# A change to a kernel

A Trainium2 kernel in raw Bass. Each change is traced through the code before it is run; then its result is given, and at the end why.

## The inputs

From the reference program:

~~~python
kernel_name = 'mk_flamingo_gated_d1_seqx_r4_8085e8'
~~~

The reference program's inputs, by name, type and shape:

~~~text
x: float32 [32, 100, 512]
ctx_1024: float32 [32, 361, 256]
g_xattn: float32 [1]
g_ffn: float32 [1]
L0_xattn_Wq: float32 [512, 2048]
L0_xattn_Wk: float32 [256, 2048]
L0_xattn_Wv: float32 [256, 2048]
L0_xattn_Wo: float32 [2048, 512]
L0_xattn_gq: float32 [128]
L0_xattn_gk: float32 [128]
L0_ffn_w_gate: float32 [2048, 512]
L0_ffn_w_up: float32 [2048, 512]
L0_ffn_w_down: float32 [512, 2048]
~~~

## The kernel

This version passes the check below. Parts that the changes do not touch are left out, as marked.

~~~python
import concourse.bass as bass
from concourse import mybir
from contextlib import ExitStack
F32 = mybir.dt.float32
BF16 = mybir.dt.bfloat16
ALU = mybir.AluOpType
ACT = mybir.ActivationFunctionType
AX_X = mybir.AxisListType.X
EPS = 1e-5
ROUND = 1.5 * 2.0 ** 23
QMAX = 127.0
def started(value):
    return not isinstance(value, int) or value > 0
# ... lines 14 to 17 left out
def attention_block(nc, x, ctx, g_xattn, wq, wk, wv, wo, gq, gk, x1):
    B, SQ, DM = x.shape
    _, SK, DC = ctx.shape
    D = gq.shape[0]
    INNER = wq.shape[1]
    H = INNER // D
    P = 128
    PAIRS = B // 2
    QT = 2 * SQ
    G = 4
    NG = H // G
    UNITS = 2 * NG
    CM = DM // P
    CC = DC // P
    KVT = -(-SK // P)
    KV = [min(P, SK - t * P) for t in range(KVT)]
    SKP = SK + SK % 2
    NT = DM // P
    ctx_rows = ctx.rearrange("b s d -> (b s) d")
    x_rows = x.rearrange("b s d -> (b s) d")
    def shared_uses(prefetch):
# ... lines 39 to 53 stand in the diff
                  + [("q", NG, h) for h in range(G)] + [("qss", NG)])
    AT_FIRST = {k: n for n, k in enumerate(first_uses)}
# ... lines 56 to 59 left out
    def use(i, key):
        if isinstance(i, int) and i < 0:
            return AT_FIRST[key], AT_FIRST[key] % 2
        last = isinstance(i, int) and i == PAIRS - 1
        k = (AT_LAST if last else AT_LOOP)[key] + len(first_uses)
        return i * USES + k, k % 2
    with ExitStack() as stack:
        def sb(name, shape, dt):
            return stack.enter_context(nc.sbuf_tensor(name, shape, dt))
        def sem(name):
            return stack.enter_context(nc.semaphore(name))
        wk_hi, wk_lo = sb("wk_hi", [P, CC, INNER], BF16), sb("wk_lo", [P, CC, INNER], BF16)
        wq_hi, wq_lo = sb("wq_hi", [P, CM, INNER], BF16), sb("wq_lo", [P, CM, INNER], BF16)
        wv_hi, wv_lo = sb("wv_hi", [P, CC, INNER], BF16), sb("wv_lo", [P, CC, INNER], BF16)
        wo_hi, wo_lo = sb("wo_hi", [P, H, DM], BF16), sb("wo_lo", [P, H, DM], BF16)
        work = sb("work", [P, 2 * INNER], F32)
        stage = work[:, :].rearrange("p (s n) -> p s n", s=2)
        khat = work[:, 0:2 * KVT * G * D].rearrange("p (u t n) -> p u t n", u=2, t=KVT)
        ksq = work[:, 2 * KVT * G * D:2 * KVT * G * D + 2 * G * D].rearrange("p (s n) -> p s n", s=2)
        assert 2 * KVT * G * D + 2 * G * D <= 2 * INNER
        ctx_raw = sb("ctx_raw", [P, 2, KVT, DC], F32)
        nat_hi, nat_lo = sb("nat_hi", [P, 2, KVT, DC], BF16), sb("nat_lo", [P, 2, KVT, DC], BF16)
        ctxT_hi, ctxT_lo = sb("ctxT_hi", [P, 2, CC, SKP], BF16), sb("ctxT_lo", [P, 2, CC, SKP], BF16)
        xin = sb("xin", [SQ, 2, DM], F32)
        xT_hi, xT_lo = sb("xT_hi", [P, CM, QT], BF16), sb("xT_lo", [P, CM, QT], BF16)
# ... lines 85 to 91 stand in the diff
        yT = sb("yT", [P, NT, QT], F32)
        xres = sb("xres", [SQ, 2, DM], F32)
        ident, ones = sb("ident", [P, P], F32), sb("ones", [P, 2], F32)
        minus_half = sb("minus_half", [P, 8], F32)
        g_row = sb("g_row", [P, 3], F32)
        gqk, gate = sb("gqk", [P, 1], F32), sb("gate", [P, 1], F32)
# ... lines 98 to 104 stand in the diff
            return stack.enter_context(nc.psum_tensor(name, [P, 512], F32))
        keys_ps = [bank(f"keys_ps{n}") for n in range(2)]
        turn_ps = [bank(f"turn_ps{n}") for n in range(2)]
        score_ps = [bank(f"score_ps{n}") for n in range(2)]
# ... lines 109 to 112 left out
        consts_ready, ident_zero, small_in = sem("consts_ready"), sem("ident_zero"), sem("small_in")
# ... lines 114 to 122 left out
        kvar_done, krs_done, khat_done = sem("kvar_done"), sem("krs_done"), sem("khat_done")
        turned, turn_hi, turn_lo = sem("turned"), sem("turn_hi"), sem("turn_lo")
        scored, nmax_done, nbias_done = sem("scored"), sem("nmax_done"), sem("nbias_done")
        exp_done, rden_done, prob_done = sem("exp_done"), sem("rden_done"), sem("prob_done")
        shared_done, shared_free = sem("shared_done"), sem("shared_free")
        ctxT_hi_done, xT_hi_done, u_hi_done = sem("ctxT_hi_done"), sem("xT_hi_done"), sem("u_hi_done")
        q_hi_done, q_sq_done, o_hi_done = sem("q_hi_done"), sem("q_sq_done"), sem("o_hi_done")
        qvar_done, qrs_done = sem("qvar_done"), sem("qrs_done")
# ... lines 131 to 142 left out
        def _(sp):
# ... lines 144 to 156 left out
            def store(i, b):
                sp.wait_ge(shared_free, use(i, ("yt", b))[0] + 1)
# ... lines 159 to 168 left out
            with sp.Fori(0, PAIRS - 1) as i:
                for b in range(2):
                    sp.wait_ge(ctxT_hi_done, (i * 2 + b + 1) * CC)
# ... lines 172 to 180 left out
            for b in range(2):
                store(PAIRS - 1, b)
            for b in range(2):
                sp.wait_ge(x1_out[b], PAIRS * 16)
        @block.tensor
        def _(eng):
            pe = nc.tensor
# ... lines 188 to 194 stand in the diff
                out = keys_ps[(KVT * u + t) % 2][0:KV[t], :]
                for c in range(CC):
                    cols = slice(t * P, t * P + KV[t])
                    last = product(pe, out, ctxT_hi[:, b, c, cols], ctxT_lo[:, b, c, cols],
                                   wk_hi[:, c, hg * 512:(hg + 1) * 512], wk_lo[:, c, hg * 512:(hg + 1) * 512],
                                   c == 0, c == CC - 1)
                last.then_inc(keys_done, 1)
            def turn_keys(i, u, h):
                n = i * (2 * G * UNITS) + (2 * G * u + h)
                if h == 0:
                    eng.wait_ge(khat_done, i * (UNITS * KVT) + KVT * (u + 1))
                if started(n - 1):
                    eng.wait_ge(turn_lo, n - 1)
                for t in range(KVT):
                    last = pe.transpose(turn_ps[h % 2][:, t * P:t * P + KV[t]],
# ... lines 210 to 216 stand in the diff
                qs = slice(b * SQ, (b + 1) * SQ)
                product(pe, score_ps[h % 2][0:SQ, 0:SK], qT_hi[:, h, qs], qT_lo[:, h, qs],
                        kT_hi[:, h, 0:SK], kT_lo[:, h, 0:SK], True, True).then_inc(scored, 1)
            def turn_probs(i, u, h):
                eng.wait_ge(prob_done, i * (UNITS * G) + (G * u + h + 1))
# ... lines 222 to 228 stand in the diff
                if c == 0:
                    eng.wait_ge(nat_ready, i * 2 + b + 1)
                    eng.wait_ge(turn_lo, i * (2 * G * UNITS) + (2 * G * u + 2 * G))
                n, k = use(i, ("u", u, c))
                if started(n - 1):
                    eng.wait_ge(shared_free, n - 1)
                for t in range(KVT):
                    cols, rows = slice(c * P, (c + 1) * P), slice(0, KV[t])
                    last = product(pe, shared_ps[k][:, 0:G * SQ], nat_hi[rows, b, t, cols], nat_lo[rows, b, t, cols],
                                   pT_hi[rows, t, :], pT_lo[rows, t, :], t == 0, t == KVT - 1)
                last.then_inc(shared_done, 1)
            def turn_ctx(i, b):
                for c in range(CC):
                    n, k = use(i, ("ctx", b, c))
                    if c == 0:
                        eng.wait_ge(ctx_in[b], (i + 2) * 32)
                    if started(n - 1):
                        eng.wait_ge(shared_free, n - 1)
                    for t in range(KVT):
                        last = pe.transpose(shared_ps[k][:, t * P:t * P + KV[t]],
                                            ctx_raw[0:KV[t], b, t, c * P:(c + 1) * P], ident[0:KV[t], 0:KV[t]])
                    last.then_inc(shared_done, 1)
            def turn_x(i, b):
                n, k = use(i, ("x", b))
                eng.wait_ge(xhat_ready, (i + 1) * 2 + b + 1)
                if started(n - 1):
                    eng.wait_ge(shared_free, n - 1)
                for c in range(CM):
                    last = pe.transpose(shared_ps[k][:, c * SQ:(c + 1) * SQ],
                                        xin[:, b, c * P:(c + 1) * P], ident[0:SQ, 0:SQ])
                last.then_inc(shared_done, 1)
            def queries(i, hg):
                w = hg % NG
                for h in range(G):
                    n, k = use(i, ("q", hg, h))
                    if hg == NG and h == 0:
                        eng.wait_ge(shared_free, use(i, ("x", 1))[0] + 1)
                    if started(n - 1):
                        eng.wait_ge(shared_free, n - 1)
                    cols = slice((w * G + h) * D, (w * G + h + 1) * D)
                    for c in range(CM):
# ... lines 270 to 279 stand in the diff
                                         qsq[:, h, b * SQ:(b + 1) * SQ], ones[:, 0:1], start=True, stop=True)
                last.then_inc(shared_done, 1)
            def heads_out(i, hg):
                for h in range(G):
                    n, k = use(i, ("o", hg, h))
                    if h == 0:
                        eng.wait_ge(shared_free, use(i, ("u", 2 * hg + 1, CC - 1))[0] + 1)
                    if started(n - 1):
                        eng.wait_ge(shared_free, n - 1)
                    cols = slice((hg * G + h) * D, (hg * G + h + 1) * D)
                    for c in range(CC):
                        last = product(pe, shared_ps[k][:, 0:QT], wv_hi[:, c, cols], wv_lo[:, c, cols],
                                       uT_hi[:, c, h, :], uT_lo[:, c, h, :], c == 0, c == CC - 1)
                    last.then_inc(shared_done, 1)
            def project(i):
                for m in range(NT):
                    n, k = use(i, ("y", m))
                    if started(n - 1):
                        eng.wait_ge(shared_free, n - 1)
                    for h in range(H):
                        if m == 0 and h == H - 1:
                            eng.wait_ge(shared_free, use(i, ("o", NG - 1, G - 1))[0] + 1)
                        last = product(pe, shared_ps[k][:, 0:QT], wo_hi[:, h, m * P:(m + 1) * P],
                                       wo_lo[:, h, m * P:(m + 1) * P], oT_hi[:, h, :], oT_lo[:, h, :],
                                       h == 0, h == H - 1)
                    last.then_inc(shared_done, 1)
                for b in range(2):
                    n, k = use(i, ("yt", b))
                    eng.wait_ge(shared_free, use(i, ("y", NT - 1))[0] + 1)
                    if started(n - 1):
                        eng.wait_ge(shared_free, n - 1)
                    for m in range(NT):
                        last = pe.transpose(shared_ps[k][0:SQ, m * P:(m + 1) * P],
                                            yT[:, m, b * SQ:(b + 1) * SQ], ident[:, :])
# ... lines 314 to 354 stand in the diff
        @block.scalar
        def _(eng):
            act = nc.scalar
            def copy(out, in_):
                return act.activation(out, in_, ACT.Copy)
            def square_keys(i, u, t):
                n = i * (UNITS * KVT) + (KVT * u + t)
                k = (KVT * u + t) % 2
                eng.wait_ge(keys_done, n + 1)
                act.activation(ksq[0:KV[t], k, :], keys_ps[k][0:KV[t], :], ACT.Square).then_inc(ksq_done, 1)
            def turn_keys_hi(i, u, h):
                eng.wait_ge(turned, i * (2 * G * UNITS) + (2 * G * u + h + 1))
                copy(kT_hi[:, h, 0:SK], turn_ps[h % 2][:, 0:SK]).then_inc(turn_hi, 1)
            def turn_probs_hi(i, u, h):
                eng.wait_ge(turned, i * (2 * G * UNITS) + (2 * G * u + G + h + 1))
# ... lines 370 to 384 stand in the diff
                eng.wait_ge(shared_done, n + 1)
                copy(uT_hi[:, c, :, (u % 2) * SQ:(u % 2 + 1) * SQ],
                     shared_ps[k][:, 0:G * SQ].rearrange("p (h q) -> p h q", h=G)).then_inc(u_hi_done, 1)
            def turn_ctx_hi(i, b):
                for c in range(CC):
                    n, k = use(i, ("ctx", b, c))
                    eng.wait_ge(shared_done, n + 1)
                    copy(ctxT_hi[:, b, c, 0:SK], shared_ps[k][:, 0:SK]).then_inc(ctxT_hi_done, 1)
# ... lines 393 to 397 left out
            def queries_hi(i, hg):
                for h in range(G):
                    n, k = use(i, ("q", hg, h))
                    eng.wait_ge(shared_done, n + 1)
                    act.activation(qsq[:, h, :], shared_ps[k][:, 0:QT], ACT.Square).then_inc(q_sq_done, 1)
                    act.activation(qT_hi[:, h, :], shared_ps[k][:, 0:QT], ACT.Copy,
                                   scale=gqk[:, 0:1]).then_inc(q_hi_done, 1)
            def heads_out_hi(i, hg):
                for h in range(G):
                    n, k = use(i, ("o", hg, h))
                    eng.wait_ge(shared_done, n + 1)
# ... lines 409 to 441 stand in the diff
            for n, (src, hi, lo) in enumerate(pieces):
# ... lines 443 to 454 stand in the diff
        @block.vector
        def _(eng):
# ... lines 457 to 459 left out
            def sum_keys(i, u, t):
                n = i * (UNITS * KVT) + (KVT * u + t)
                k = (KVT * u + t) % 2
                eng.wait_ge(ksq_done, n + 1)
                dve.tensor_reduce(kss[0:KV[t], k, :], ksq[0:KV[t], k, :].rearrange("p (h d) -> p h d", h=G),
                                  AX_X, ALU.add).then_inc(kss_done, 1)
            def scale_keys(i, u, t):
                n = i * (UNITS * KVT) + (KVT * u + t)
                k = (KVT * u + t) % 2
                eng.wait_ge(krs_done, n + 1)
                rs = krs[0:KV[t], k, :].unsqueeze(2).broadcast_to([KV[t], G, D])
                dve.tensor_tensor(khat[0:KV[t], u % 2, t, :].rearrange("p (h d) -> p h d", h=G),
                                  keys_ps[k][0:KV[t], :].rearrange("p (h d) -> p h d", h=G),
                                  rs, ALU.mult).then_inc(khat_done, 1)
            def turn_keys_lo(i, u, h):
                eng.wait_ge(turn_hi, i * (2 * G * UNITS) + (2 * G * u + h + 1))
                low(kT_lo[:, h, 0:SK], turn_ps[h % 2][:, 0:SK], kT_hi[:, h, 0:SK]).then_inc(turn_lo, 1)
            def turn_probs_lo(i, u, h):
                eng.wait_ge(turn_hi, i * (2 * G * UNITS) + (2 * G * u + G + h + 1))
                cols = slice(h * SQ, (h + 1) * SQ)
# ... lines 480 to 497 stand in the diff
                eng.wait_ge(u_hi_done, i * (UNITS * CC) + (u * CC + c + 1))
                cols = slice((u % 2) * SQ, (u % 2 + 1) * SQ)
                low(uT_lo[:, c, :, cols], shared_ps[k][:, 0:G * SQ].rearrange("p (h q) -> p h q", h=G),
                    uT_hi[:, c, :, cols]).then_inc(shared_free, 1)
            def turn_ctx_lo(i, b):
                for c in range(CC):
                    n, k = use(i, ("ctx", b, c))
                    eng.wait_ge(ctxT_hi_done, ((i + 1) * 2 + b) * CC + c + 1)
                    low(ctxT_lo[:, b, c, 0:SK], shared_ps[k][:, 0:SK],
                        ctxT_hi[:, b, c, 0:SK]).then_inc(shared_free, 1)
            def turn_x_lo(i, b):
# ... lines 509 to 511 left out
                low(xT_lo[:, :, cols], shared_ps[k][:, 0:CM * SQ].rearrange("p (c q) -> p c q", c=CM),
                    xT_hi[:, :, cols]).then_inc(shared_free, 1)
            def x_stats(i, b):
                eng.wait_ge(x_in[b], (i + 2) * 16)
                dve.bn_stats(ln_st[:, b, :], xin[:, b, :]).then_inc(ln_st_done, 1)
                eng.wait_ge(ln_st_done, (i + 1) * 2 + b + 1)
                eng.sem_inc(dve_passed, 1)
                dve.bn_aggr(ln_mv[:, b, :], ln_st[:, b, :]).then_inc(ln_mv_done, 1)
            def queries_lo(i, hg):
                for h in range(G):
                    n, k = use(i, ("q", hg, h))
                    eng.wait_ge(q_hi_done, (i * NG + hg) * G + h + 1)
# ... lines 524 to 529 stand in the diff
                                  ALU.add).then_inc(shared_free, 1)
            def heads_out_lo(i, hg):
                for h in range(G):
                    n, k = use(i, ("o", hg, h))
                    eng.wait_ge(o_hi_done, i * H + hg * G + h + 1)
                    low(oT_lo[:, hg * G + h, :], shared_ps[k][:, 0:QT],
                        oT_hi[:, hg * G + h, :]).then_inc(shared_free, 1)
            def residual(i):
                for m in range(NT):
                    n, k = use(i, ("y", m))
                    eng.wait_ge(shared_done, n + 1)
                    dve.tensor_copy(yT[:, m, :], shared_ps[k][:, 0:QT]).then_inc(shared_free, 1)
                for b in range(2):
# ... lines 543 to 545 left out
                    dve.scalar_tensor_tensor(out=xres[:, b, :], in0=shared_ps[k][0:SQ, :], scalar=gate[0:SQ, 0:1],
                                             in1=xres[:, b, :], op0=ALU.mult,
# ... lines 548 to 590 stand in the diff
            dve.tensor_tensor(gqk[:, :], g_row[:, 0:1], g_row[:, 1:2], ALU.mult).then_inc(gqk_ready, 1)
            turn_ctx_lo(-1, 0), turn_ctx_lo(-1, 1), turn_x_lo(-1, 0), turn_x_lo(-1, 1)
            for n, (src, hi, lo) in enumerate(pieces):
                eng.wait_ge(w_hi_done, n + 1)
# ... lines 595 to 607 stand in the diff
        @block.gpsimd
        def _(eng):
            pool = nc.gpsimd
            def key_scale(i, u, t):
                n = i * (UNITS * KVT) + (KVT * u + t)
                k = (KVT * u + t) % 2
                eng.wait_ge(kss_done, n + 1)
                eng.sem_inc(pool_passed, 1)
                pool.tensor_scalar(kvar[0:KV[t], k, :], kss[0:KV[t], k, :], 1.0 / D, EPS,
                                   ALU.mult, ALU.add).then_inc(kvar_done, 1)
                eng.wait_ge(kvar_done, n + 1)
                pool.tensor_tensor(krs[0:KV[t], k, :], kvar[0:KV[t], k, :], minus_half[0:KV[t], 0:G],
                                   ALU.pow).then_inc(krs_done, 1)
# ... lines 621 to 627 stand in the diff
                eng.sem_inc(pool_passed, 1)
# ... lines 629 to 631 left out
                pool.tensor_tensor(ln_rstd[:, b:b + 1], ln_var[:, b:b + 1], minus_half[0:SQ, 0:1],
                                   ALU.pow).then_inc(ln_rstd_done, 1)
# ... lines 634 to 637 left out
            def split_ctx(i, b):
                eng.wait_ge(ctx_in[b], (i + 2) * 32)
                eng.sem_inc(pool_passed, 1)
                if not (isinstance(i, int) and i < 0):
                    eng.wait_ge(shared_done, use(i, ("u", UNITS - 2 + b, CC - 1))[0] + 1)
                    eng.sem_inc(pool_passed, 1)
                for part, (rows, tiles) in enumerate(((P, slice(0, KVT - 1)), (KV[-1], slice(KVT - 1, KVT)))):
# ... lines 645 to 647 left out
                    last = pool.tensor_tensor(nat_lo[0:rows, b, tiles, :], raw, nat_hi[0:rows, b, tiles, :],
                                              ALU.subtract)
# ... lines 650 to 678 stand in the diff
def ffn_block(nc, x1, g_ffn, w_gate, w_up, w_down, out):
    TOK, DM = x1.shape
    F = w_gate.shape[0]
    P = 128
    TILES = TOK // P
    CM, FT = DM // P, F // P
    CH = 512
# ... lines 686 to 691 left out
    with ExitStack() as stack:
        def sb(name, shape, dt):
            return stack.enter_context(nc.sbuf_tensor(name, shape, dt))
# ... lines 695 to 700 left out
        ident, ones = sb("ident2", [P, P], F32), sb("ones2", [P, P], F32)
        minus_half = sb("minus_half2", [P, 1], F32)
# ... lines 703 to 722 left out
        small_in, gate_ready, consts_ready, ident_zero = (
# ... lines 724 to 767 left out
        def _(eng):
            pool = nc.gpsimd
            pool.memset(ident[:, :], 0.0).then_inc(ident_zero, 1)
            pool.memset(ones[:, :], 1.0).then_inc(consts_ready, 1)
            pool.memset(minus_half[:, :], -0.5).then_inc(consts_ready, 1)
# ... lines 773 to 776 left out
            def layernorm(t, s):
                eng.wait_ge(mv_done, t + 1)
                eng.sem_inc(pool_passed, 1)
                pool.tensor_scalar(var[:, :], mv[:, 1:2], EPS, None, ALU.add).then_inc(var_done, 1)
                eng.wait_ge(var_done, t + 1)
                pool.tensor_tensor(rstd[:, :], var[:, :], minus_half[:, :], ALU.pow).then_inc(rstd_done, 1)
                eng.wait_ge(rstd_done, t + 1)
                eng.sem_inc(pool_passed, 1)
                pool.tensor_scalar(xin[:, s, :], xin[:, s, :], mv[:, 0:1], rstd[:, 0:1],
                                   ALU.subtract, ALU.mult).then_inc(xhat_done, 1)
# ... lines 787 to 792 left out
        def _(eng):
# ... lines 794 to 798 left out
            for w in range(3):
                eng.wait_ge(tern, w + 1)
                for a in range(CM if w < 2 else FT):
                    for o in range(0, FT if w < 2 else CM, OB):
                        if started(n - 1):
                            eng.wait_ge(w_ready, n - 1)
                        for k in range(OB):
                            last = pe.transpose(turn_ps[n % 2][:, k * P:(k + 1) * P],
# ... lines 807 to 907 left out
            def x_stats(t, s):
                eng.wait_ge(xin_in[s], (t - s) * 8 + 16)
                dve.bn_stats(st[:, :], xin[:, s, :]).then_inc(st_done, 1)
                eng.wait_ge(st_done, t + 1)
                eng.sem_inc(dve_passed, 1)
                dve.bn_aggr(mv[:, :], st[:, :]).then_inc(mv_done, 1)
# ... lines 914 to 986 left out
def build(nc, x, ctx, g_xattn, g_ffn, wq, wk, wv, wo, gq, gk, w_gate, w_up, w_down, out):
    B, SQ, DM = x.shape
# ... lines 989 to 1007 left out
~~~

## The check

Each version is built for the chip and then run in the instruction-level simulator with its race detector on. The run must end, and the outputs must be finite and agree with the reference within bounds. A version can fail by a data race, a semaphore race, a deadlock, NaN or inf, wrong values, a read of memory that it has not written, or a refusal by the build. The simulator fills memory that was never written with NaN and refuses most reads of bytes that still belong to an earlier tile.

## Change 1, to the kernel above

~~~diff
--- before.py
+++ after.py
@@ -39,15 +39,14 @@
         order = []
         for u in range(UNITS):
             order += [("u", u, c) for c in range(CC)]
+            if u % 2 == 0 and (u // 2 + 1 < NG or prefetch):
+                order += [("q", u // 2 + 1, h) for h in range(G)] + [("qss", u // 2 + 1)]
+            if u % 2 == 1:
+                order += [("o", u // 2, h) for h in range(G)]
+            if prefetch and u == UNITS - 4:
+                order += [("ctx", 0, c) for c in range(CC)]
             if prefetch and u == UNITS - 3:
-                order += [("ctx", 0, c) for c in range(CC)]
-            if prefetch and u == UNITS - 2:
                 order += [("ctx", 1, c) for c in range(CC)] + [("x", 0), ("x", 1)]
-            if u % 2 == 1:
-                hg = u // 2 + 1
-                if hg < NG or prefetch:
-                    order += [("q", hg, h) for h in range(G)] + [("qss", hg)]
-                order += [("o", hg - 1, h) for h in range(G)]
         order += [("y", n) for n in range(NT)] + [("yt", b) for b in range(2)]
         return order
     first_uses = ([("ctx", b, c) for b in range(2) for c in range(CC)] + [("x", 0), ("x", 1)]
@@ -85,7 +84,7 @@
         qT_hi, qT_lo = sb("qT_hi", [P, G, QT], BF16), sb("qT_lo", [P, G, QT], BF16)
         qsq = sb("qsq", [P, G, QT], F32)
         kT_hi, kT_lo = sb("kT_hi", [P, G, SKP], BF16), sb("kT_lo", [P, G, SKP], BF16)
-        prob = sb("prob", [SQ, G, KVT * P], F32)
+        prob = sb("prob", [SQ, 2, G, KVT * P], F32)
         pT_hi, pT_lo = sb("pT_hi", [P, KVT, G * SQ], BF16), sb("pT_lo", [P, KVT, G * SQ], BF16)
         uT_hi, uT_lo = sb("uT_hi", [P, CC, G, QT], BF16), sb("uT_lo", [P, CC, G, QT], BF16)
         oT_hi, oT_lo = sb("oT_hi", [P, H, QT], BF16), sb("oT_lo", [P, H, QT], BF16)
@@ -98,7 +97,7 @@
         ln_st, ln_mv = sb("ln_st", [SQ, 2, 6], F32), sb("ln_mv", [SQ, 2, 2], F32)
         ln_var, ln_rstd = sb("ln_var", [SQ, 2], F32), sb("ln_rstd", [SQ, 2], F32)
         kss, kvar, krs = (sb(n, [P, 2, G], F32) for n in ("kss", "kvar", "krs"))
-        qvar, qrs = sb("qvar", [SQ, 2 * G], F32), sb("qrs", [SQ, 2 * G], F32)
+        qvar, qrs = sb("qvar", [SQ, 2 * G], F32), sb("qrs", [SQ, 2, 2 * G], F32)
         nmax, nbias = sb("nmax", [SQ, UNITS * G], F32), sb("nbias", [SQ, UNITS * G], F32)
         den, rden = sb("den", [SQ, UNITS * G], F32), sb("rden", [SQ, UNITS * G], F32)
         def bank(name):
@@ -188,7 +187,7 @@
             def keys(i, u, t):
                 v = u % UNITS
                 hg, b, n = v // 2, v % 2, i * (UNITS * KVT) + (KVT * u + t)
-                if u >= UNITS and t == 0:
+                if UNITS <= u < UNITS + 2 and t == 0:
                     eng.wait_ge(shared_free, use(i, ("ctx", b, CC - 1))[0] + 1)
                 if started(n - 1):
                     eng.wait_ge(khat_done, n - 1)
@@ -210,7 +209,7 @@
                                         khat[0:KV[t], u % 2, t, h * D:(h + 1) * D], ident[0:KV[t], 0:KV[t]])
                 last.then_inc(turned, 1)
             def scores(i, u, h):
-                hg, b = u // 2, u % 2
+                b = u % 2
                 eng.wait_ge(turn_lo, i * (2 * G * UNITS) + (2 * G * u + h + 1))
                 if h >= 2:
                     eng.wait_ge(exp_done, i * (UNITS * G) + (G * u + h - 1))
@@ -222,7 +221,7 @@
                 eng.wait_ge(turn_lo, i * (2 * G * UNITS) + (2 * G * u + G + h - 1))
                 for t in range(KVT):
                     last = pe.transpose(turn_ps[h % 2][:, t * SQ:(t + 1) * SQ],
-                                        prob[:, h, t * P:(t + 1) * P], ident[0:SQ, 0:SQ])
+                                        prob[:, u % 2, h, t * P:(t + 1) * P], ident[0:SQ, 0:SQ])
                 last.then_inc(turned, 1)
             def mixed(i, u, c):
                 b = u % 2
@@ -270,10 +269,10 @@
                         last = product(pe, shared_ps[k][:, 0:QT], wq_hi[:, c, cols], wq_lo[:, c, cols],
                                        xT_hi[:, c, :], xT_lo[:, c, :], c == 0, c == CM - 1)
                     last.then_inc(shared_done, 1)
+            def query_squares(i, hg):
                 n, k = use(i, ("qss", hg))
                 eng.wait_ge(q_sq_done, (i * NG + hg + 1) * G)
-                if started(n - 1):
-                    eng.wait_ge(shared_free, n - 1)
+                eng.wait_ge(shared_free, n - 1)
                 for b in range(2):
                     for h in range(G):
                         last = pe.matmul(shared_ps[k][0:SQ, b * G + h:b * G + h + 1],
@@ -314,41 +313,51 @@
                     last.then_inc(shared_done, 1)
             def pair(i, last_pair):
                 for u in range(UNITS):
-                    ahead2, ahead1 = u + 2 < UNITS or not last_pair, u + 1 < UNITS or not last_pair
-                    scores(i, u, 0), scores(i, u, 1)
-                    if ahead2:
-                        keys(i, u + 2, 0)
-                    scores(i, u, 2), scores(i, u, 3)
-                    if ahead2:
-                        keys(i, u + 2, 1)
+                    ahead1, ahead2, ahead3 = (u + k < UNITS or not last_pair for k in (1, 2, 3))
+                    more_queries = u % 2 == 0 and (u // 2 + 1 < NG or not last_pair)
                     turn_probs(i, u, 0), turn_probs(i, u, 1)
-                    if ahead2:
-                        keys(i, u + 2, 2)
+                    if ahead3:
+                        keys(i, u + 3, 0)
                     turn_probs(i, u, 2), turn_probs(i, u, 3)
                     if ahead1:
-                        turn_keys(i, u + 1, 0), turn_keys(i, u + 1, 1)
+                        scores(i, u + 1, 0), scores(i, u + 1, 1)
+                    if ahead3:
+                        keys(i, u + 3, 1)
                     mixed(i, u, 0)
+                    if ahead2:
+                        turn_keys(i, u + 2, 0), turn_keys(i, u + 2, 1)
                     if ahead1:
-                        turn_keys(i, u + 1, 2), turn_keys(i, u + 1, 3)
+                        scores(i, u + 1, 2), scores(i, u + 1, 3)
                     mixed(i, u, 1)
+                    if more_queries:
+                        queries(i, u // 2 + 1)
+                    if ahead2:
+                        turn_keys(i, u + 2, 2), turn_keys(i, u + 2, 3)
+                    if ahead3:
+                        keys(i, u + 3, 2)
+                    if more_queries:
+                        query_squares(i, u // 2 + 1)
+                    if u % 2 == 1:
+                        heads_out(i, u // 2)
+                    if not last_pair and u == UNITS - 4:
+                        turn_ctx(i, 0)
                     if not last_pair and u == UNITS - 3:
-                        turn_ctx(i, 0)
-                    if not last_pair and u == UNITS - 2:
                         turn_ctx(i, 1), turn_x(i, 0), turn_x(i, 1)
-                    if u % 2 == 1:
-                        if u // 2 + 1 < NG or not last_pair:
-                            queries(i, u // 2 + 1)
-                        heads_out(i, u // 2)
                 project(i)
             eng.wait_ge(consts_ready, 4)
             turn_ctx(-1, 0), turn_ctx(-1, 1), turn_x(-1, 0), turn_x(-1, 1)
             eng.wait_ge(w_lo_done, len(pieces))
-            for u in range(UNITS, UNITS + 2):
+            for u in range(UNITS, UNITS + 3):
                 for t in range(KVT):
                     keys(-1, u, t)
-            queries(-1, NG)
+                if u == UNITS:
+                    queries(-1, NG), query_squares(-1, NG)
             for h in range(G):
                 turn_keys(-1, UNITS, h)
+            for h in range(G):
+                scores(-1, UNITS, h)
+            for h in range(G):
+                turn_keys(-1, UNITS + 1, h)
             with eng.Fori(0, PAIRS - 1) as i:
                 pair(i, False)
             pair(PAIRS - 1, True)
@@ -370,15 +379,16 @@
                 copy(pT_hi[:, :, h * SQ:(h + 1) * SQ],
                      turn_ps[h % 2][:, 0:KVT * SQ].rearrange("p (t q) -> p t q", t=KVT)).then_inc(turn_hi, 1)
             def softmax_exp(i, u, h):
-                col, r = G * u + h, (u % 2) * G + h
-                eng.wait_ge(nbias_done, i * (UNITS * G) + (col + 1))
-                act.activation(prob[:, h, 0:SK], score_ps[h % 2][0:SQ, 0:SK], ACT.Exp,
-                               bias=nbias[:, col:col + 1], scale=qrs[:, r:r + 1],
+                v = u % UNITS
+                col, r = G * v + h, (v % 2) * G + h
+                eng.wait_ge(nbias_done, i * (UNITS * G) + (G * u + h + 1))
+                act.activation(prob[:, v % 2, h, 0:SK], score_ps[h % 2][0:SQ, 0:SK], ACT.Exp,
+                               bias=nbias[:, col:col + 1], scale=qrs[:, v // 2 % 2, r:r + 1],
                                accum_out=den[:, col:col + 1]).then_inc(exp_done, 1)
             def normalise(i, u, h):
-                col = G * u + h
-                eng.wait_ge(rden_done, i * (UNITS * G) + (col + 1))
-                act.activation(prob[:, h, 0:SK], prob[:, h, 0:SK], ACT.Copy,
+                col = G * (u % UNITS) + h
+                eng.wait_ge(rden_done, i * (UNITS * G) + (G * u + h + 1))
+                act.activation(prob[:, u % 2, h, 0:SK], prob[:, u % 2, h, 0:SK], ACT.Copy,
                                scale=rden[:, col:col + 1]).then_inc(prob_done, 1)
             def mixed_hi(i, u, c):
                 n, k = use(i, ("u", u, c))
@@ -409,33 +419,38 @@
                     copy(oT_hi[:, hg * G + h, :], shared_ps[k][:, 0:QT]).then_inc(o_hi_done, 1)
             def pair(i, last_pair):
                 for u in range(UNITS):
-                    ahead2, ahead1 = u + 2 < UNITS or not last_pair, u + 1 < UNITS or not last_pair
-                    softmax_exp(i, u, 0), softmax_exp(i, u, 1)
-                    if ahead2:
-                        square_keys(i, u + 2, 0)
-                    normalise(i, u, 0), normalise(i, u, 1)
-                    softmax_exp(i, u, 2), softmax_exp(i, u, 3)
-                    if ahead2:
-                        square_keys(i, u + 2, 1)
-                    normalise(i, u, 2), normalise(i, u, 3)
+                    ahead1, ahead2, ahead3 = (u + k < UNITS or not last_pair for k in (1, 2, 3))
+                    more_queries = u % 2 == 0 and (u // 2 + 1 < NG or not last_pair)
                     turn_probs_hi(i, u, 0), turn_probs_hi(i, u, 1)
-                    if ahead2:
-                        square_keys(i, u + 2, 2)
+                    if ahead3:
+                        square_keys(i, u + 3, 0)
                     turn_probs_hi(i, u, 2), turn_probs_hi(i, u, 3)
                     if ahead1:
-                        turn_keys_hi(i, u + 1, 0), turn_keys_hi(i, u + 1, 1)
+                        softmax_exp(i, u + 1, 0), softmax_exp(i, u + 1, 1)
+                    if ahead3:
+                        square_keys(i, u + 3, 1)
+                    if ahead1:
+                        normalise(i, u + 1, 0), normalise(i, u + 1, 1)
                     mixed_hi(i, u, 0)
+                    if ahead2:
+                        turn_keys_hi(i, u + 2, 0), turn_keys_hi(i, u + 2, 1)
                     if ahead1:
-                        turn_keys_hi(i, u + 1, 2), turn_keys_hi(i, u + 1, 3)
+                        softmax_exp(i, u + 1, 2), softmax_exp(i, u + 1, 3)
                     mixed_hi(i, u, 1)
+                    if ahead1:
+                        normalise(i, u + 1, 2), normalise(i, u + 1, 3)
+                    if more_queries:
+                        queries_hi(i, u // 2 + 1)
+                    if ahead2:
+                        turn_keys_hi(i, u + 2, 2), turn_keys_hi(i, u + 2, 3)
+                    if ahead3:
+                        square_keys(i, u + 3, 2)
+                    if u % 2 == 1:
+                        heads_out_hi(i, u // 2)
+                    if not last_pair and u == UNITS - 4:
+                        turn_ctx_hi(i, 0)
                     if not last_pair and u == UNITS - 3:
-                        turn_ctx_hi(i, 0)
-                    if not last_pair and u == UNITS - 2:
                         turn_ctx_hi(i, 1), turn_x_hi(i, 0), turn_x_hi(i, 1)
-                    if u % 2 == 1:
-                        if u // 2 + 1 < NG or not last_pair:
-                            queries_hi(i, u // 2 + 1)
-                        heads_out_hi(i, u // 2)
             eng.wait_ge(small_in, 48)
             act.activation(gate[:, :], g_row[:, 2:3], ACT.Tanh).then_inc(gate_ready, 1)
             turn_ctx_hi(-1, 0), turn_ctx_hi(-1, 1), turn_x_hi(-1, 0), turn_x_hi(-1, 1)
@@ -443,12 +458,18 @@
                 eng.wait_ge(w_in[n % 2], 16 * (n // 2 + 1))
                 copy(hi, staged(n, hi)).then_inc(w_hi_done, 1)
             eng.wait_ge(gqk_ready, 1)
-            for u in range(UNITS, UNITS + 2):
+            for u in range(UNITS, UNITS + 3):
                 for t in range(KVT):
                     square_keys(-1, u, t)
-            queries_hi(-1, NG)
+                if u == UNITS:
+                    queries_hi(-1, NG)
             for h in range(G):
                 turn_keys_hi(-1, UNITS, h)
+            for h in range(G):
+                softmax_exp(-1, UNITS, h)
+                normalise(-1, UNITS, h)
+            for h in range(G):
+                turn_keys_hi(-1, UNITS + 1, h)
             with eng.Fori(0, PAIRS - 1) as i:
                 pair(i, False)
             pair(PAIRS - 1, True)
@@ -480,18 +501,19 @@
                 low(pT_lo[:, :, cols], turn_ps[h % 2][:, 0:KVT * SQ].rearrange("p (t q) -> p t q", t=KVT),
                     pT_hi[:, :, cols]).then_inc(turn_lo, 1)
             def row_max(i, u, h):
-                col, r = G * u + h, (u % 2) * G + h
+                v = u % UNITS
+                col, r, n = G * v + h, (v % 2) * G + h, i * (UNITS * G) + (G * u + h + 1)
                 if h == 0:
                     eng.wait_ge(qrs_done, i * NG + u // 2 + 1)
-                eng.wait_ge(scored, i * (UNITS * G) + (col + 1))
+                eng.wait_ge(scored, n)
                 dve.tensor_reduce(nmax[:, col:col + 1], score_ps[h % 2][0:SQ, 0:SK], AX_X, ALU.max,
                                   negate=True).then_inc(nmax_done, 1)
-                eng.wait_ge(nmax_done, i * (UNITS * G) + (col + 1))
-                dve.tensor_tensor(nbias[:, col:col + 1], nmax[:, col:col + 1], qrs[:, r:r + 1],
+                eng.wait_ge(nmax_done, n)
+                dve.tensor_tensor(nbias[:, col:col + 1], nmax[:, col:col + 1], qrs[:, v // 2 % 2, r:r + 1],
                                   ALU.mult).then_inc(nbias_done, 1)
             def row_sum(i, u, h):
-                col = G * u + h
-                eng.wait_ge(exp_done, i * (UNITS * G) + (col + 1))
+                col = G * (u % UNITS) + h
+                eng.wait_ge(exp_done, i * (UNITS * G) + (G * u + h + 1))
                 dve.reciprocal(rden[:, col:col + 1], den[:, col:col + 1]).then_inc(rden_done, 1)
             def mixed_lo(i, u, c):
                 n, k = use(i, ("u", u, c))
@@ -524,6 +546,7 @@
                     dve.scalar_tensor_tensor(out=qT_lo[:, h, :], in0=shared_ps[k][:, 0:QT], scalar=gqk[:, 0:1],
                                              in1=qT_hi[:, h, :], op0=ALU.mult,
                                              op1=ALU.subtract).then_inc(shared_free, 1)
+            def query_squares_out(i, hg):
                 n, k = use(i, ("qss", hg))
                 eng.wait_ge(shared_done, n + 1)
                 dve.tensor_scalar(qvar[:, :], shared_ps[k][0:SQ, 0:2 * G], D * EPS, None,
@@ -548,43 +571,48 @@
                                              op1=ALU.add).then_inc(shared_free, 1)
             def pair(i, last_pair):
                 for u in range(UNITS):
-                    ahead2, ahead1 = u + 2 < UNITS or not last_pair, u + 1 < UNITS or not last_pair
-                    row_max(i, u, 0), row_max(i, u, 1)
-                    row_sum(i, u, 0), row_sum(i, u, 1)
+                    ahead1, ahead2, ahead3 = (u + k < UNITS or not last_pair for k in (1, 2, 3))
+                    more_queries = u % 2 == 0 and (u // 2 + 1 < NG or not last_pair)
+                    turn_probs_lo(i, u, 0), turn_probs_lo(i, u, 1)
+                    if ahead3:
+                        sum_keys(i, u + 3, 0)
+                    turn_probs_lo(i, u, 2), turn_probs_lo(i, u, 3)
+                    if ahead1:
+                        row_max(i, u + 1, 0), row_max(i, u + 1, 1)
+                    if ahead3:
+                        scale_keys(i, u + 3, 0)
+                    if ahead1:
+                        row_sum(i, u + 1, 0), row_sum(i, u + 1, 1)
+                    if ahead3:
+                        sum_keys(i, u + 3, 1)
+                    mixed_lo(i, u, 0)
                     if ahead2:
-                        sum_keys(i, u + 2, 0)
-                    row_max(i, u, 2), row_max(i, u, 3)
+                        turn_keys_lo(i, u + 2, 0), turn_keys_lo(i, u + 2, 1)
+                    if ahead3:
+                        scale_keys(i, u + 3, 1)
+                    if ahead1:
+                        row_max(i, u + 1, 2), row_max(i, u + 1, 3)
+                    mixed_lo(i, u, 1)
+                    if ahead1:
+                        row_sum(i, u + 1, 2), row_sum(i, u + 1, 3)
+                    if more_queries:
+                        queries_lo(i, u // 2 + 1)
                     if ahead2:
-                        scale_keys(i, u + 2, 0)
-                    row_sum(i, u, 2), row_sum(i, u, 3)
-                    if ahead2:
-                        sum_keys(i, u + 2, 1)
-                    turn_probs_lo(i, u, 0)
-                    if ahead2:
-                        scale_keys(i, u + 2, 1)
-                    turn_probs_lo(i, u, 1)
-                    if ahead2:
-                        sum_keys(i, u + 2, 2)
-                    turn_probs_lo(i, u, 2)
-                    if ahead2:
-                        scale_keys(i, u + 2, 2)
-                    turn_probs_lo(i, u, 3)
-                    if ahead1:
-                        turn_keys_lo(i, u + 1, 0), turn_keys_lo(i, u + 1, 1)
-                    mixed_lo(i, u, 0)
-                    if ahead1:
-                        turn_keys_lo(i, u + 1, 2), turn_keys_lo(i, u + 1, 3)
-                    mixed_lo(i, u, 1)
-                    if not last_pair and u in (3, 4):
-                        x_stats(i, u - 3)
+                        turn_keys_lo(i, u + 2, 2), turn_keys_lo(i, u + 2, 3)
+                    if ahead3:
+                        sum_keys(i, u + 3, 2)
+                    if more_queries:
+                        query_squares_out(i, u // 2 + 1)
+                    if u % 2 == 1:
+                        heads_out_lo(i, u // 2)
+                    if ahead3:
+                        scale_keys(i, u + 3, 2)
+                    if not last_pair and u in (2, 3):
+                        x_stats(i, u - 2)
+                    if not last_pair and u == UNITS - 4:
+                        turn_ctx_lo(i, 0)
                     if not last_pair and u == UNITS - 3:
-                        turn_ctx_lo(i, 0)
-                    if not last_pair and u == UNITS - 2:
                         turn_ctx_lo(i, 1), turn_x_lo(i, 0), turn_x_lo(i, 1)
-                    if u % 2 == 1:
-                        if u // 2 + 1 < NG or not last_pair:
-                            queries_lo(i, u // 2 + 1)
-                        heads_out_lo(i, u // 2)
                 residual(i)
             x_stats(-1, 0), x_stats(-1, 1)
             eng.wait_ge(small_in, 48)
@@ -595,13 +623,19 @@
                 low(lo, staged(n, hi), hi).then_inc(w_lo_done, 1)
             eng.wait_ge(gqk_ready, 1)
             eng.wait_ge(gate_ready, 1)
-            for u in range(UNITS, UNITS + 2):
+            for u in range(UNITS, UNITS + 3):
                 for t in range(KVT):
                     sum_keys(-1, u, t)
                     scale_keys(-1, u, t)
-            queries_lo(-1, NG)
+                if u == UNITS:
+                    queries_lo(-1, NG), query_squares_out(-1, NG)
             for h in range(G):
                 turn_keys_lo(-1, UNITS, h)
+            for h in range(G):
+                row_max(-1, UNITS, h)
+                row_sum(-1, UNITS, h)
+            for h in range(G):
+                turn_keys_lo(-1, UNITS + 1, h)
             with eng.Fori(0, PAIRS - 1) as i:
                 pair(i, False)
             pair(PAIRS - 1, True)
@@ -621,7 +655,7 @@
             def query_scale(i, hg):
                 n, k = use(i, ("qss", hg))
                 eng.wait_ge(shared_free, n + 1)
-                pool.tensor_tensor(qrs[:, :], qvar[:, :], minus_half[0:SQ, :], ALU.pow).then_inc(qrs_done, 1)
+                pool.tensor_tensor(qrs[:, hg % 2, :], qvar[:, :], minus_half[0:SQ, :], ALU.pow).then_inc(qrs_done, 1)
             def layernorm(i, b):
                 n = (i + 1) * 2 + b + 1
                 eng.wait_ge(ln_mv_done, n)
@@ -650,29 +684,31 @@
                 last.then_inc(nat_ready, 1)
             def pair(i, last_pair):
                 for u in range(UNITS):
-                    ahead2 = u + 2 < UNITS or not last_pair
-                    if ahead2:
-                        key_scale(i, u + 2, 0), key_scale(i, u + 2, 1), key_scale(i, u + 2, 2)
-                    if not last_pair and u in (3, 4):
-                        layernorm(i, u - 3)
-                    if u % 2 == 1 and (u // 2 + 1 < NG or not last_pair):
+                    ahead1, ahead2, ahead3 = (u + k < UNITS or not last_pair for k in (1, 2, 3))
+                    more_queries = u % 2 == 0 and (u // 2 + 1 < NG or not last_pair)
+                    if ahead3:
+                        key_scale(i, u + 3, 0), key_scale(i, u + 3, 1), key_scale(i, u + 3, 2)
+                    if more_queries:
                         query_scale(i, u // 2 + 1)
+                    if not last_pair and u in (2, 3):
+                        layernorm(i, u - 2)
                     if not last_pair and u >= UNITS - 2:
                         split_ctx(i, u - (UNITS - 2))
             pool.memset(ident[:, :], 0.0).then_inc(ident_zero, 1)
             pool.memset(ones[:, :], 1.0).then_inc(consts_ready, 1)
             pool.memset(minus_half[:, :], -0.5).then_inc(consts_ready, 1)
-            pool.memset(prob[:, :, SK:KVT * P], 0.0).then_inc(consts_ready, 1)
+            pool.memset(prob[:, :, :, SK:KVT * P], 0.0).then_inc(consts_ready, 1)
             eng.wait_ge(ident_zero, 1)
             pool.affine_select(out=ident[:, :], in_=ident[:, :], compare_op=ALU.not_equal, fill=1.0, base=0,
                                pattern=[[-1, P]], channel_multiplier=1).then_inc(consts_ready, 1)
             eng.wait_ge(consts_ready, 4)
             layernorm(-1, 0), layernorm(-1, 1)
             split_ctx(-1, 0), split_ctx(-1, 1)
-            for u in range(UNITS, UNITS + 2):
+            for u in range(UNITS, UNITS + 3):
                 for t in range(KVT):
                     key_scale(-1, u, t)
-            query_scale(-1, NG)
+                if u == UNITS:
+                    query_scale(-1, NG)
             with eng.Fori(0, PAIRS - 1) as i:
                 pair(i, False)
             pair(PAIRS - 1, True)
~~~

### Trace

1. The diff, hunk by hunk.
 - `shared_uses`: new order of shared PSUM uses (`q`/`qss` after even units, `o` after odd, `ctx` at UNITS-4 and UNITS-3).
 - `prob` gains a slot dimension of 2; `qrs` gains a slot dimension of 2.
 - PE `keys`: the ctx wait is limited to units UNITS and UNITS+1. `scores` drops `hg`. `turn_probs` reads `prob[:, u % 2, ...]`. `query_squares` is split out of `queries`.
 - PE `pair` and prologue: keys run three units ahead, turned keys two, scores one.
 - ACT `softmax_exp`, `normalise`, `pair` and prologue: same shift, with `v = u % UNITS`.
 - DVE `row_max`, `row_sum`, `query_squares_out`, `pair` and prologue: same shift.
 - Pool `query_scale` writes `qrs[:, hg % 2, :]`; key scales run three ahead; the `prob` memset widens.
 - Not changed: `khat` (`u=2` slots), `scale_keys`, and the numbering in `turn_keys`, `turn_keys_hi` and `turn_keys_lo`.

2. Sizes. The code uses `hg * 512` for G = 4 heads, so D = 128. Key tiles 0, 1 and 2 give KVT = 3. The assertion `2 * KVT * G * D + 2 * G * D <= 2 * INNER` needs 3072 + 1024 = 4096 <= 2 * INNER, so INNER >= 2048. With INNER = 2048, H = 16, NG = 4 and UNITS = 8. Larger sizes do not alter the prologue counts below, since i = -1 cancels the UNITS offset.

3. Shared order. Does the PE issue match the list? For unit 0 it issues `mixed` 0 and 1, `queries`, `query_squares`; the list has `u`, `q`, `qss`. For unit 1 it issues `mixed`, then `heads_out`; the list has `u`, `o`. Unit 4 adds ctx 0, and unit 5 adds ctx 1 and x after `o`. These agree on PE, ACT and DVE. In `query_squares`, dropping `started` leaves an int wait with n-1 well above zero, because the prologue has placed ctx, x and q uses before it.

4. `prob` slots. `softmax_exp(u+1)` writes slot (u+1)%2 while `turn_probs(u)` reads u%2. The previous reader of the written slot is `turn_probs(u-1)`. ACT has run `turn_probs_hi(u-1)` after waiting for `turned`, so that read is finished. The memset covers the padding columns in both slots. `qrs` slot for hg = NG is 0, and `v // 2 % 2` is 0 for v = 0, so writer and reader agree.

5. `khat` in the steady loop. Unit u writes keys u+3 into slot (u+1)%2. Its previous contents, unit u+1, were turned in loop unit u-1, and DVE passed `turn_keys_lo(u+1)` before `scale_keys(u+3, 0)`. In the loop the two slots suffice by program order.

6. `khat` in the prologue. Does the same hold there? DVE runs `for u in range(UNITS, UNITS + 3)` with `scale_keys(-1, u, t)`, writing `khat[0:KV[t], u % 2, t, :]`. The slots are 8%2 = 0, 9%2 = 1 and 10%2 = 0. Unit 10 therefore writes slot 0 again, while unit 8 is turned only after the loop. The old loop stopped at UNITS+1, so it used slots 0 and 1 once each.

7. What orders those writes with the transposes? PE `turn_keys(-1, 8, 0)` waits `khat_done >= -24 + 3 * 9 = 3`. Earlier in its queue, `keys(-1, 10, 2)` has n = -24 + 32 = 8 and waited `khat_done >= 7`. So PE has seen seven scale writes, that is, through unit 10 tile 0. Writes 8 and 9 (unit 10, tiles 1 and 2, slot 0) are not covered. The turn-bank wait is absent: n = -64 + 64 = 0, and `started(-1)` is false.

8. Is there an order in the other direction? `scale_keys(-1, 10, 2)` waits `krs_done >= 9`, which descends through `kvar_done`, `kss_done`, `ksq_done` to `keys_done >= 9`, posted by the last key product. The transposes of unit 8 come after that product on PE, and their completion is in `turned`. DVE learns of it only through `turn_hi` in `turn_keys_lo(-1, 8, h)`, which stands after the scale loop. Hence the PE reads of heads 0 and 1 in `khat[:, 0, 2, :]` and the DVE write of the same bytes have no order. The architecture overview in the Trainium skill says engines run in parallel and synchronise only through semaphores; this is an unordered access to SBUF. Tile 1 is equally exposed through write 8.

9. Even where the write happens to come first, tile 0 of slot 0 already holds unit 10 (head group 1) instead of unit 8, since PE saw write 7. So the values would also be wrong.

10. Turn counts. The prologue next runs `turn_keys(-1, 9, 0)`: n = -64 + 8 * 9 = 8, so PE waits `turn_lo >= 7`. At that point only `turn_keys_lo(-1, 8, 0..3)` has posted, giving 4, because no probabilities have been turned yet. The numbering still assumes four probability turns between key units. ACT `turn_keys_hi(-1, 9, 0)` likewise waits `turned >= 9`, where only unit 8's four exist. No remaining increment can reach these counts: PE is blocked before any further turn. This is a certain deadlock.

11. Which comes first? `turn_lo` reaches 4 only after DVE has finished its scale loop, including write 9 to `khat` slot 0. `scores(-1, 8, h)` needs `turn_lo` at h + 1, so PE reaches the stuck wait only after the racing write has run. The conflicting accesses therefore occur strictly before the machine stops.

12. The rest, briefly. `scores` waits -64 + 64 + h + 1, which the four low parts satisfy. `row_max` waits `qrs_done >= -4 + 4 + 1 = 1`, which `query_scale(-1, NG)` gives. Neither repairs step 8. Space growth is one `prob` slot and a few bytes of `qrs`; the total cannot be formed from the printed lines.

13. Weighing. Three faults lie in the prologue: the unordered reuse of `khat` slot 0, the wrong key unit in it, and the stale turn numbering that hangs PE. All lie on every schedule, and the race is executed first, so with the detector on the expected report is a data race on `khat` between the PE transposes and the DVE multiply. If the detector did not stop the run, the hang at `turn_lo >= 7` would follow.

Verdict before the run: it fails with a data race (chance of passing: 2 in 100).

### Result

The version failed with a data race.

~~~text
RaceCondition: Single-core race (core 0)
WRITE(work) without proper synchronization with prior op READ(work) which is PE instruction #132, but this WRITE is only synchronized with PE instructions through #124.
Prior Instruction I-352 :  PE Matmult out=[dt.float32@turn_ps0_set+128:[[512, 128], [1, 128]]] in=[dt.float32@ident_set:[[128, 128], [1, 128]], dt.float32@work_set+512:[[4096, 128], [1, 128]]] start_tensor_calc=True stop_tensor_calc=True is_transpose=True tile_size=(128, 128) tile_position=(0, 0) 
Current Instruction I-4512 : DVE TensorTensor wait:S[krs_done]>=8 out=[dt.float32@work_set+512:[[4096, 128], [1, 512]]] in=[dt.float32@keys_ps1_set:[[512, 128], [1, 512]], dt.float32@krs_set+4:[[8, 128], [1, 4], [0, 128]]] op=AluOpType.mult  update:S[khat_done]++1
~~~

## Trying a fix

Steps 6 to 8 found it: I-4512, the DVE write behind krs_done>=8, is unit 10 tile 1 at work+512, covered only through PE #124 while transpose #132 reads it. Unit 8 must be turned first, and step 10's turn numbering must follow the new order.

~~~diff
--- before.py
+++ after.py
@@ -63,4 +63,10 @@
         k = (AT_LAST if last else AT_LOOP)[key] + len(first_uses)
         return i * USES + k, k % 2
+    def key_turn(i, u, h):
+        first = isinstance(i, int) and i < 0 and u == UNITS
+        return i * (2 * G * UNITS) + (2 * G * u + h - (0 if first else G))
+    def prob_turn(i, u, h):
+        final = isinstance(i, int) and i == PAIRS - 1 and u == UNITS - 1
+        return i * (2 * G * UNITS) + (2 * G * u + h + (G if final else 2 * G))
     with ExitStack() as stack:
         def sb(name, shape, dt):
@@ -200,5 +206,5 @@
                 last.then_inc(keys_done, 1)
             def turn_keys(i, u, h):
-                n = i * (2 * G * UNITS) + (2 * G * u + h)
+                n = key_turn(i, u, h)
                 if h == 0:
                     eng.wait_ge(khat_done, i * (UNITS * KVT) + KVT * (u + 1))
@@ -211,5 +217,5 @@
             def scores(i, u, h):
                 b = u % 2
-                eng.wait_ge(turn_lo, i * (2 * G * UNITS) + (2 * G * u + h + 1))
+                eng.wait_ge(turn_lo, key_turn(i, u, h + 1))
                 if h >= 2:
                     eng.wait_ge(exp_done, i * (UNITS * G) + (G * u + h - 1))
@@ -219,5 +225,5 @@
             def turn_probs(i, u, h):
                 eng.wait_ge(prob_done, i * (UNITS * G) + (G * u + h + 1))
-                eng.wait_ge(turn_lo, i * (2 * G * UNITS) + (2 * G * u + G + h - 1))
+                eng.wait_ge(turn_lo, prob_turn(i, u, h - 1))
                 for t in range(KVT):
                     last = pe.transpose(turn_ps[h % 2][:, t * SQ:(t + 1) * SQ],
@@ -228,5 +234,5 @@
                 if c == 0:
                     eng.wait_ge(nat_ready, i * 2 + b + 1)
-                    eng.wait_ge(turn_lo, i * (2 * G * UNITS) + (2 * G * u + 2 * G))
+                    eng.wait_ge(turn_lo, prob_turn(i, u, G))
                 n, k = use(i, ("u", u, c))
                 if started(n - 1):
@@ -353,6 +359,7 @@
                 if u == UNITS:
                     queries(-1, NG), query_squares(-1, NG)
-            for h in range(G):
-                turn_keys(-1, UNITS, h)
+                if u == UNITS + 1:
+                    for h in range(G):
+                        turn_keys(-1, UNITS, h)
             for h in range(G):
                 scores(-1, UNITS, h)
@@ -373,8 +380,8 @@
                 act.activation(ksq[0:KV[t], k, :], keys_ps[k][0:KV[t], :], ACT.Square).then_inc(ksq_done, 1)
             def turn_keys_hi(i, u, h):
-                eng.wait_ge(turned, i * (2 * G * UNITS) + (2 * G * u + h + 1))
+                eng.wait_ge(turned, key_turn(i, u, h + 1))
                 copy(kT_hi[:, h, 0:SK], turn_ps[h % 2][:, 0:SK]).then_inc(turn_hi, 1)
             def turn_probs_hi(i, u, h):
-                eng.wait_ge(turned, i * (2 * G * UNITS) + (2 * G * u + G + h + 1))
+                eng.wait_ge(turned, prob_turn(i, u, h + 1))
                 copy(pT_hi[:, :, h * SQ:(h + 1) * SQ],
                      turn_ps[h % 2][:, 0:KVT * SQ].rearrange("p (t q) -> p t q", t=KVT)).then_inc(turn_hi, 1)
@@ -464,6 +471,7 @@
                 if u == UNITS:
                     queries_hi(-1, NG)
-            for h in range(G):
-                turn_keys_hi(-1, UNITS, h)
+                if u == UNITS + 1:
+                    for h in range(G):
+                        turn_keys_hi(-1, UNITS, h)
             for h in range(G):
                 softmax_exp(-1, UNITS, h)
@@ -494,8 +502,8 @@
                                   rs, ALU.mult).then_inc(khat_done, 1)
             def turn_keys_lo(i, u, h):
-                eng.wait_ge(turn_hi, i * (2 * G * UNITS) + (2 * G * u + h + 1))
+                eng.wait_ge(turn_hi, key_turn(i, u, h + 1))
                 low(kT_lo[:, h, 0:SK], turn_ps[h % 2][:, 0:SK], kT_hi[:, h, 0:SK]).then_inc(turn_lo, 1)
             def turn_probs_lo(i, u, h):
-                eng.wait_ge(turn_hi, i * (2 * G * UNITS) + (2 * G * u + G + h + 1))
+                eng.wait_ge(turn_hi, prob_turn(i, u, h + 1))
                 cols = slice(h * SQ, (h + 1) * SQ)
                 low(pT_lo[:, :, cols], turn_ps[h % 2][:, 0:KVT * SQ].rearrange("p (t q) -> p t q", t=KVT),
@@ -630,6 +638,7 @@
                 if u == UNITS:
                     queries_lo(-1, NG), query_squares_out(-1, NG)
-            for h in range(G):
-                turn_keys_lo(-1, UNITS, h)
+                if u == UNITS + 1:
+                    for h in range(G):
+                        turn_keys_lo(-1, UNITS, h)
             for h in range(G):
                 row_max(-1, UNITS, h)
~~~

DVE reaches unit 10's scales only after turn_keys_lo of unit 8, which descends from the PE transposes, so slot 0 is free. The turns are now counted as keys 8, keys 9, then probabilities u and keys u + 2; the last probabilities lose one group of four. No memory is added. The main risk is a hazard in a left-out line, such as an SP load, that the new unit order exposes; the printed waits appear consistent. Chance of passing: 85 in 100.

The patched version passed the check.

The run confirms that the race is gone and that the renumbered turns run to the end with outputs in bounds; it was not run on a chip. The move and the renumbering were tested only together, so neither is proven alone. The patch cures the fault and keeps the prefetch distances. In the prologue, unit 10's key products now stand behind unit 8's transposes.

## Why change 1 failed

The deciding rule, from the Trainium skill's architecture overview, is that engines synchronise only through semaphores and that unsynchronised access to the same memory is a real hazard. The earlier kernel was protected because its prologue prepared units 8 and 9 alone, one `khat` slot each. The hang has its own rule: a count waited for must be reachable by increments that do not themselves depend on that wait. A chip would be harmed too (not run).

The trace in hindsight. The forecast was right. Steps 6 to 8 decided the race. Step 8 works through tile 2 and calls tile 1 "equally exposed"; tile 1 is the reported one. The row length 4096 confirms step 2's choice of INNER = 2048, so UNITS = 8.

Step 9's overwritten tile 0 (not run) goes with the same moved block. Step 10's hang recounts: `turn_keys(-1, 9, 0)` waits for `turn_lo` at 7 with 4 posted (not run). The patched version lacks it: `key_turn(-1, 9, 0)` is -64 + 72 - 4 = 4, so the wait is for 3.

To carry over. When a prefetch distance grows, run the prologue by hand with the slot modulus: the write that first reuses a slot last read by another engine needs a wait, at it or earlier in its engine's queue, that covers the slot's last readers directly or through a chain of waits. Then recount every semaphore whose numbering assumed the old order.
